# A change to a kernel

A Trainium2 kernel in raw Bass. Each change is traced through the code before it is run; then its result is given, and at the end why.

## The inputs

From the reference program:

~~~python
kernel_name = 'mk_prb_d2_jaxref_r8_1374e3'
~~~

The reference program's inputs, by name, type and shape:

~~~text
L0_attn_x: float32 [32, 256, 128]
L0_attn_W_qkv: float32 [128, 384]
L0_attn_W_out: float32 [128, 128]
L0_ffn_router_w: float32 [64, 128]
L0_ffn_e_bias: float32 [64]
L0_ffn_Wg: float32 [64, 128, 64]
L0_ffn_Wu: float32 [64, 128, 64]
L0_ffn_Wd: float32 [64, 64, 128]
L0_ffn_SWg: float32 [128, 128]
L0_ffn_SWu: float32 [128, 128]
L0_ffn_SWd: float32 [128, 128]
L1_attn_Wq: float32 [128, 128]
L1_attn_bq: float32 [128]
L1_attn_Wk: float32 [128, 128]
L1_attn_bk: float32 [128]
L1_attn_Wv: float32 [128, 128]
L1_attn_bv: float32 [128]
L1_attn_Wm1: float32 [256, 128]
L1_attn_bm1: float32 [128]
L1_attn_Wm2: float32 [128, 128]
L1_attn_bm2: float32 [128]
L1_attn_Wo: float32 [256, 128]
L1_attn_bo: float32 [128]
L1_ffn_gate_w: float32 [8, 128]
L1_ffn_w1: float32 [8, 256, 128]
L1_ffn_w2: float32 [8, 128, 256]
L1_ffn_w3: float32 [8, 256, 128]
~~~

## The kernel

This version passes the check below. Parts that the changes do not touch are left out, as marked.

~~~python
from contextlib import ExitStack
import concourse.bass as bass
import numpy as np
from concourse import mybir
FP32 = mybir.dt.float32
FP32R = mybir.dt.float32r
INT32 = mybir.dt.int32
ALU = mybir.AluOpType
ACT = mybir.ActivationFunctionType
AX = mybir.AxisListType.X
P = 128
SEQ = 256
TOKENS = 32 * SEQ
CHUNK = 512
ROWS = CHUNK // P
SEQS = CHUNK // SEQ
CHUNKS = TOKENS // CHUNK
HEADS, HEAD = 16, 8
ROPE_BASE = 500000.0
EXPERTS0, FF0, GROUPS0, TOP_GROUPS0, TOP0, SCALE0 = 64, 64, 8, 4, 8, 2.5
EXPERTS1, FF1, TOP1 = 8, 256, 2
WINDOW, TOP_KEYS = 4, 8
PAIRS0 = EXPERTS0 * FF0 // P
TILES0 = PAIRS0 + 1
HALVES1 = FF1 // P
PARTS1 = EXPERTS1 * HALVES1
FAR = -1.0e30
CHOSEN = -5.0e29
EPS_LN, EPS_DEN, EPS_W = 1e-5, 1e-6, 1e-20
KEYS = [(0, P), (P, SEQ)]
KEYCOLS = P + SEQ
STAGES_W = 4
RING = 4
LAG = 3
TILES_UNDER_XS, TILES_UNDER_XST, TILES_UNDER_WEIGHTS = 9, 15, 27
HBUFS = 4
COEF_TILES = 4
COEF_RING = 3
COEF_LOADS = PAIRS0 // COEF_TILES
TILES = CHUNKS * TILES0
SPARSE = CHUNKS - 1
SPARE1 = EXPERTS1 - 1
BLOCKS1 = TOP1 * SPARSE + SPARE1
REGION = SPARSE * CHUNK
SLOTS = EXPERTS1 * REGION + SPARE1 * CHUNK
SPARSE_UNITS = BLOCKS1 * HALVES1
UNITS1 = SPARSE_UNITS + PARTS1
STEPS = TILES + UNITS1 + 8
ROW1 = P + 2
COMBINE = UNITS1 - 3
COMBINED = STEPS - TILES - COMBINE
KEY0 = 1 << 17
BUFS1 = 5
XPLACES = 8
XBUFS = 3
YRING = 7
PROLOGUE_SPLITS = 22
SPLITS = TILES0 + PARTS1
ATTENTION0 = [(0, "kv0"), (1, "kv1"), (2, "kv2"), (3, "kv3"), (4, "k_rope"), (5, "q"), (6, "q_cos"), (6, "q_swap"), (7, "q_sin"), (8, "q_min"),
              (12, "feat_exp"), (13, "q_feat"), (14, "k_feat"), (16, "kvsum"), (17, "kvmask"), (18, "den"), (19, "den_inv"), (19, "num"),
              (20, "mix"), (21, "mixT")]
FINISH0 = [(3, "yT"), (4, "y_add")]
ROUTE0 = [(0, "stats0"), (2, "norm0"), (4, "xT0"), (5, "x_lo0"), (8, "logit0"), (12, "score_exp"), (13, "sigmoid0"), (16, "sigmoid1"),
          (18, "choice"), (18, "pair4"), (19, "pair2"), (20, "pair1"), (21, "gtop"), (22, "gstrike"), (23, "groups"), (24, "top8"),
          (25, "strike"), (26, "weigh"), (28, "coefT")]
ROUTE1 = [(5, "stats1"), (7, "norm1"), (8, "xT1"), (9, "x_lo1"), (10, "logit1"), (11, "top1"), (13, "gate_exp"), (23, "softmax"), (28, "select"),
          (30, "rank"), (31, "key"), (32, "first2"), (33, "slot"), (34, "send0"), (35, "send1"), (36, "send2"), (37, "send3"),
          (39, "send4"), (40, "send5"), (41, "send6"), (42, "send7")]
ROUTE1_LAST = [(5, "stats1"), (7, "norm1"), (8, "xT1"), (9, "x_lo1"), (10, "logit1"), (11, "top1"), (13, "gate_exp"), (14, "softmax"), (15, "select"),
               (17, "rank"), (18, "key"), (19, "first2"), (20, "slot"), (20, "table"), (21, "send0"), (21, "send1"), (22, "send2"), (22, "send3"),
               (23, "send4"), (23, "send5"), (24, "send6"), (24, "send7")]
ROUTE1_DENSE = [(5, "stats1"), (7, "norm1"), (8, "xT1"), (9, "x_lo1"), (10, "logit1"), (11, "top1"), (13, "gate_exp"), (23, "softmax"), (28, "select"),
                (30, "gates"), (33, "gatesT")]
ATTENTION1 = [(10, "q1"), (11, "k1"), (12, "s0"), (13, "s0_mask"), (13, "s1"), (14, "s1_mask"), (15, "top"), (16, "strike0"), (17, "strike1"),
              (18, "attend_exp"), (19, "v1"), (21, "sum0"), (22, "sum1"), (23, "p0"), (24, "p1"), (24, "near"), (25, "self"), (26, "mixa"),
              (26, "add1"), (27, "mixa_add"), (27, "add2"), (28, "add3"), (29, "add4"), (31, "mixl"), (32, "mixl_add")]
PREP1 = [(28, "w1"), (29, "fold"), (30, "fold_lo"), (31, "zero")]
FIRST_ROWS = [(-5, "xsT", 0), (-4, "xs_lo", 0), (-3, "xsT", 1), (-2, "xs_lo", 1)]
TAKES = {"xT0": "x_lo0", "logit0": "score_exp", "coefT": "coefT", "kv0": "kv0", "kv1": "kv1", "kv2": "kv2", "kv3": "kv3",
         "q": "q_cos", "q_swap": "q_sin", "kvsum": "kvmask", "den": "den_inv", "num": "mix", "mixT": "mixT", "yT": "y_add", "fold": "fold_lo",
         "xT1": "x_lo1", "logit1": "top1", "rank": "key", "q1": "q1", "k1": "k1", "s0": "s0_mask", "s1": "s1_mask", "v1": "v1", "p0": "p0",
         "p1": "p1", "near": "near", "self": "add4", "mixa": "mixa_add", "mixl": "mixl_add", "xsT": "xs_lo", "ysT": "ys",
         "gatesT": "gatesT"}
def make_plan():
    plan = [[] for _ in range(STEPS)]
    prologue = []
    n = 0
    for _, what in ROUTE0:
        prologue.append((what, 0))
        if n < PROLOGUE_SPLITS:
            prologue.append(("split", n))
            n += 1
    for g in range(TILES):
        c, j = divmod(g, TILES0)
        if n < SPLITS:
            plan[g].append(("split", n))
            n += 1
        steps = [(FINISH0, c - 1)] if c > 0 else []
        steps += [(ATTENTION0, c)]
        steps += [(ROUTE0, c + 1)] if c + 1 < CHUNKS else []
        steps += [(ROUTE1 if c < SPARSE else ROUTE1_LAST, c - 1), (ATTENTION1, c - 1)] if c > 0 else [(PREP1, 0)]
        plan[g] += [(what, c - 2) for at, what in ROUTE1 if at == j + TILES0 and c > 1]
        plan[g] += [(what, key) for table, key in steps for at, what in table if at == j]
    for at, what, key in FIRST_ROWS:
        plan[TILES + at].append((what, key))
    for u, steps in enumerate(plan[TILES:]):
        t, f = divmod(u, HALVES1)
        if f == 0 and 3 <= t < BLOCKS1 + 3:
            steps += [("ys", t - 3)] + [(f"put{r}", t - 3) for r in range(ROWS)]
        if t + 2 < BLOCKS1:
            steps.append(("xs_lo" if f else "xsT", t + 2))
        if f == 1 and 2 <= t < BLOCKS1 + 2:
            steps.append(("ysT", t - 2))
        steps += [(what, CHUNKS - 1) for table in (FINISH0, ROUTE1_DENSE, ATTENTION1) for at, what in table if at == u]
        steps += [("combine", c) for c in range(COMBINED) if u == COMBINE + c]
        steps += [(what, BLOCKS1) for at, what in ((3, "ysT"), (4, "last")) if u == UNITS1 - 1 + at]
    used, count, held, free = {}, [0, 0, 0], {}, [0, 1, 2]
    for g, steps in enumerate([prologue] + plan):
        for what, key in steps:
            if what in TAKES:
                assert free, (g - 1 - TILES, what, key, held)
                b = free.pop(0)
                used[what, key] = (b, count[b])
                count[b] += 1
                held.setdefault((TAKES[what], key), []).append(b)
            free += held.pop((what, key), [])
    return prologue, plan, used
def build_program(nc, x, ffn_w, att0_w, att0_f, att0_c, e_bias, att1_w, att1_f, att1_b, att1_c, common_c, out):
    ctx = ExitStack()
    with ctx:
        def sb(name, shape, dtype=FP32, within=ctx):
            return within.enter_context(nc.sbuf_tensor(name, [P] + list(shape), dtype))
        def sem(name):
            return ctx.enter_context(nc.semaphore(name))
        def dram(name, shape, dtype=FP32):
            return nc.dram_tensor(name, tuple(shape), dtype, kind="Internal").ap()
        slots_x = dram("slots_x", [SLOTS, ROW1])
        y_kept = dram("y_kept", [TOP1 * TOKENS + BLOCKS1 * CHUNK, P])
        x1_kept = dram("x1_kept", [CHUNKS, P, CHUNK])
        coef_kept = dram("coef_kept", [CHUNKS, EXPERTS0, CHUNK])
        gates_kept = dram("gates_kept", [EXPERTS1, CHUNK])
        w_kept = dram("w_kept", [PARTS1, P, 2 * 2 * P])
        xres = sb("xres", [RING, ROWS, P])
        xnT = sb("xnT", [2, 2, CHUNK], FP32R)
        xnT1 = sb("xnT1", [2, CHUNK], FP32R)
        coef = sb("coef", [ROWS, EXPERTS0])
        coefT = sb("coefT", [CHUNK])
        coef_b = sb("coef_b", [COEF_RING, COEF_TILES, CHUNK])
        silu_h = sb("silu_h", [HBUFS, CHUNK])
        yT = sb("yT", [CHUNK])
# ... lines 151 to 157 left out
        region0, steps16, upto8, numbers, row_of = (common[:, 3 * P + a:3 * P + b] for a, b in (
            (0, 8), (8, 24), (24, 88), (88, 88 + BLOCKS1), (88 + BLOCKS1, 88 + BLOCKS1 + ROWS)))
        w_out = sb("w_out", [P])
        stats = sb("stats", [2, ROWS, 6])
        mean_var = sb("mean_var", [2, ROWS, 2])
        rstd = sb("rstd", [2, ROWS])
        shift = sb("shift", [2, ROWS])
        minus_half = sb("minus_half", [ROWS])
        c0 = sb("att0_const", [P + 4 * SEQ + HEADS])
        same_head = c0[:, 0:P]
        cosq, sinq, cosk, sink = (c0[:, P + n * SEQ:P + (n + 1) * SEQ] for n in range(4))
        head_of = c0[:, P + 4 * SEQ:]
        w0 = sb("w0", [2, 4 * P + EXPERTS0], FP32R)
        bias0 = sb("bias0", [EXPERTS0])
        kf = sb("kf", [CHUNK])
        qf = sb("qf", [CHUNK])
# ... lines 174 to 176 left out
        kv = sb("kv", [SEQS, P + HEADS])
        den_inv = sb("den_inv", [ROWS * HEADS])
        score0 = sb("score0", [ROWS * EXPERTS0])
        sfc = sb("sfc", [ROWS * EXPERTS0])
# ... lines 181 to 188 left out
        wsum0 = sb("wsum0", [ROWS])
        causal = sb("causal", [KEYCOLS])
        w1 = sb("w1", [2, 5 * P + EXPERTS1], FP32R)
        w_local = sb("w_local", [P])
        b1 = sb("b1", [6])
        b_q, b_k, b_v, b_m1, b_m2, b_o = (b1[:, n:n + 1] for n in range(6))
        best1 = sb("best1", [ROWS, 8])
        top_neg = sb("top_neg", [ROWS])
        psum1 = sb("psum1", [ROWS])
        gate = sb("gate", [ROWS, EXPERTS1])
        gtop = sb("gtop", [ROWS, 8])
        gtwo = sb("gtwo", [ROWS, 8])
        gleft = sb("gleft", [ROWS, EXPERTS1])
# ... lines 202 to 222 left out
        w_split = sb("w_split", [2, 2, 2, P], FP32R, within=early)
        raw1 = sb("raw1", [5 * P + EXPERTS1], within=early)
        f1 = sb("f1", [3 * P], within=early)
        w_m2T, w_ol, w_og = (f1[:, n * P:(n + 1) * P] for n in range(3))
        early.close()
        qT = sb("qT", [CHUNK])
# ... lines 229 to 234 left out
        ffn0 = ExitStack()
        w_gu = sb("w_gu", [TILES0, 2, 2, P], FP32R, within=ffn0)
        w_dn = sb("w_dn", [TILES0, P], within=ffn0)
        ffn0.close()
        at_rows = ExitStack()
# ... lines 240 to 245 left out
        ys = sb("ys", [BUFS1, ROWS, P])
        x1_back = sb("x1_back", [SPARSE - 6, CHUNK])
        raw0 = silu_h[:, :, :].rearrange("p a b -> p (a b)")[:, 0:4 * P + EXPERTS0]
        def bank(name):
            return ctx.enter_context(nc.psum_tensor(name, [P, CHUNK], FP32))
# ... lines 251 to 253 left out
        ps_side = [bank("ps_side0"), bank("ps_side1"), bank("ps_side2")]
        x_in = [sem(f"x_in{n}") for n in range(RING)]
        w_in = [sem(f"w_in{n}") for n in range(STAGES_W)]
        common_in, raw0_in, c0_in, w_out_in, bias0_in, w_dn_in = (sem(n) for n in ("common_in", "raw0_in", "c0_in", "w_out_in", "bias0_in", "w_dn_in"))
        raw1_in, causal_in, f1_in, b1_in = (sem(n) for n in ("raw1_in", "causal_in", "f1_in", "b1_in"))
        w_kept_out = [sem("w_kept_out0"), sem("w_kept_out1")]
        zero_out, x1_out, gates_out, gates_in, x1_in, stored = (sem(n) for n in ("zero_out", "x1_out", "gates_out", "gates_in", "x1_in", "stored"))
# ... lines 261 to 266 left out
        dve_h1, dve_h = (sem(n) for n in ("dve_h1", "dve_h"))
        coef_out, coef_in = sem("coef_out"), [sem(f"coef_in{n}") for n in range(COEF_RING)]
        act_whi, dve_wlo = sem("act_whi"), sem("dve_wlo")
        side_done = [sem(f"side_done{n}") for n in range(3)]
# ... lines 271 to 283 left out
        dve_own = sem("dve_own")
        prologue, plan, used = make_plan()
        def done(what, key):
            b, n = used[what, key]
            return side_done[b], n + 1
        def read(what, key):
            b, n = used[what, key]
            return side_read[b], n + 1
        def wait_bank(eng, what, key):
            b, n = used[what, key]
            if n > 0:
                eng.wait_ge(side_read[b], n)
            return ps_side[b]
        def side_bank(what, key):
            return ps_side[used[what, key][0]]
        def f32(ap):
            return ap.bitcast(FP32)
        def seqs(ap):
            return ap.rearrange("p (s t) -> p s t", s=SEQS)
        def sent_all(eng, c):
            eng.wait_ge(sent[c % 2], 16 * TOP1 * ROWS * (c // 2 + 1))
        def x1_at(c):
            if c < SPARSE - 6:
                return x1_back[:, c]
            if c < SPARSE - 2:
                return coef_b[:, 2, c - SPARSE + 6]
            return (kf, qf)[c - SPARSE + 2][:, :]
        def by_row(ap):
            return ap.rearrange("p (r e) -> p r e", r=ROWS)
        def flat(ap):
            return ap.rearrange("p r d -> p (r d)")
        def tile_of(g):
            return divmod(g, TILES0)
        def scaled_before(g):
            if g >= TILES:
                return CHUNKS * PAIRS0 + max(g - TILES - SPARSE_UNITS, 0)
            c, j = tile_of(g)
            return c * PAIRS0 + j
        def dense(g):
            return TILES + SPARSE_UNITS <= g < TILES + UNITS1
        def scaled(g):
            return dense(g) or g < TILES and g % TILES0 < PAIRS0
        ffn1_w = ffn_w[TILES0:]
        x_rows = x.rearrange("(c r p) d -> c p r d", r=ROWS, p=P)
        out_rows = out.rearrange("(c r p) d -> c p r d", r=ROWS, p=P)
        y_rows = y_kept[0:TOP1 * TOKENS].rearrange("(k c p r) d -> c p k (r d)", k=TOP1, c=CHUNKS, p=P)
        place = [(s, at, width) for s in range(SEQS) for at, width in KEYS]
        MIX1 = [(2 * s + n, 2 * s + v, (s, k)) for s in range(SEQS) for n, v, k in ((0, 0, 0), (1, 0, 1), (1, 1, 2))]
        def sync(eng):
            def load_weights(n):
                eng.dma_start(w_raw[:, n % STAGES_W], ffn_w[n, :, 0:2 * P].rearrange("p (k d) -> p k d", k=2)).then_inc(w_in[n % STAGES_W], 16)
            def load_x(c):
                eng.dma_start(xres[:, c % RING], x_rows[c]).then_inc(x_in[c % RING], 16)
            def clear(c):
                if c == 0:
                    eng.wait_ge(pool_clear, 2)
                    eng.dma_start(slots_x[EXPERTS1 * REGION:].rearrange("(p m r) d -> p m (r d)", p=P, m=SPARE1),
                                  flat(empty).unsqueeze(1).to_broadcast([P, SPARE1, ROWS * ROW1])).then_inc(zero_out, 16)
                rows = slots_x[0:EXPERTS1 * REGION].rearrange("(e c p r) d -> c p e (r d)", e=EXPERTS1, c=SPARSE, p=P)[c]
                eng.wait_ge(zero_out, 16 * (c + 1))
                eng.dma_start(rows, flat(empty).unsqueeze(1).to_broadcast([P, EXPERTS1, ROWS * ROW1])).then_inc(zero_out, 16)
            load_x(0)
            eng.dma_start(common[:, :], common_c).then_inc(common_in, 16)
            eng.dma_start(raw0, att0_w).then_inc(raw0_in, 16)
            eng.dma_start(c0[:, :], att0_c).then_inc(c0_in, 16)
            eng.dma_start(w_out[:, :], att0_f).then_inc(w_out_in, 16)
            eng.dma_start(bias0[:, :], e_bias.partition_broadcast(P)).then_inc(bias0_in, 16)
            for n in range(STAGES_W):
                load_weights(n)
            eng.dma_start(w_dn[:, :], ffn_w[0:TILES0, :, 2 * P:].rearrange("n p d -> p n d")).then_inc(w_dn_in, 16)
            for c in range(1, RING):
                load_x(c)
            eng.dma_start(raw1[:, :], att1_w).then_inc(raw1_in, 16)
            eng.dma_start(causal[:, :], att1_c).then_inc(causal_in, 16)
            eng.dma_start(f1[:, :], att1_f).then_inc(f1_in, 16)
            eng.dma_start(b1[:, :], att1_b).then_inc(b1_in, 16)
            def keep_coef(c):
                eng.wait_ge(*read("coefT", c))
                eng.dma_start(coef_kept[c], coefT[0:EXPERTS0, :]).then_inc(coef_out, 16)
                eng.wait_ge(coef_out, 16 * (c + 1))
            def load_coef(c, k):
                q = c * COEF_LOADS + k
                if q >= COEF_RING:
                    eng.wait_ge(dve_h, COEF_TILES * (q - COEF_RING + 1))
                rows = coef_kept[c].rearrange("(t h) n -> h t n", h=2)
                for h in range(2):
                    eng.dma_start(coef_b[h * FF0:(h + 1) * FF0, q % COEF_RING],
                                  rows[h, k * COEF_TILES:(k + 1) * COEF_TILES].partition_broadcast(FF0)).then_inc(coef_in[q % COEF_RING], 16)
            loaded = 0
            early_splits = sum(what == "split" for what, _ in prologue)
            for n in range(SPLITS):
                eng.wait_ge(dve_wlo, n + 1)
                if n + STAGES_W < SPLITS:
                    load_weights(n + STAGES_W)
                if n >= TILES0:
                    k = n - TILES0
                    eng.dma_start(w_kept[k].rearrange("p (a b d) -> p a b d", a=2, b=2), f32(w_split[:, k % 2])).then_inc(w_kept_out[k % 2], 16)
                if n == early_splits - 1:
                    keep_coef(0)
                while n >= early_splits - 1 and loaded < COEF_LOADS and n - early_splits >= COEF_TILES * (loaded - COEF_RING + 1) + 1:
                    load_coef(0, loaded)
                    loaded += 1
            assert loaded == COEF_LOADS
            clear(0)
            def keep_x1(c):
                eng.wait_ge(*read("mixl", c))
                eng.dma_start(x1_kept[c], flat(xres[:, c % RING])).then_inc(x1_out, 16)
            def load_x1(c):
                eng.dma_start(x1_at(c), x1_kept[c]).then_inc(x1_in, 16)
            def load_y(c):
                if c >= YRING:
                    eng.wait_ge(dve_out, c - YRING + 1)
                eng.dma_start(y_back[:, c % YRING], y_rows[c]).then_inc(y_in[c % YRING], 16)
            def store_out(c):
                eng.wait_ge(dve_out, c + 1)
                eng.dma_start(out_rows[c], x1_at(c).rearrange("p (r d) -> p r d", r=ROWS)).then_inc(stored, 16)
            for c in range(1, CHUNKS):
                keep_coef(c)
                load_coef(c, 0)
                if c >= 2:
                    keep_x1(c - 2)
                    if c - 2 + RING < CHUNKS:
                        eng.wait_ge(x1_out, 16 * (c - 1))
                        load_x(c - 2 + RING)
                for k in range(1, COEF_LOADS):
                    load_coef(c, k)
                    if k == COEF_RING and c < SPARSE:
                        clear(c)
            eng.wait_ge(dve_table, 1)
            for k in range(2):
                eng.wait_ge(w_kept_out[k], 16 * PARTS1 // 2)
            eng.wait_ge(pe_up, (CHUNKS - 1) * TILES0 + TILES_UNDER_XS)
            sent_all(eng, SPARSE - 2)
            sent_all(eng, SPARSE - 1)
            load_rows(eng, 0)
            load_rows(eng, 1)
            eng.wait_ge(pe_up, (CHUNKS - 1) * TILES0 + TILES_UNDER_WEIGHTS)
            for t in range(BUFS1):
                load_weights1(eng, t)
                if t + 2 <= BUFS1:
                    load_rows(eng, t + 2)
            keep_x1(SPARSE - 1)
            for t in range(BLOCKS1 + EXPERTS1 - BUFS1):
                if t + BUFS1 + 1 < BLOCKS1:
                    load_rows(eng, t + BUFS1 + 1)
                load_weights1(eng, t + BUFS1)
                if t == 1:
                    eng.wait_ge(pe_down, TILES)
                    eng.wait_ge(dve_h, CHUNKS * PAIRS0)
                    eng.wait_ge(x1_out, 16 * SPARSE)
                if 1 <= t <= SPARSE:
                    load_x1(t - 1)
                if t == 19:
                    eng.wait_ge(*read("gatesT", CHUNKS - 1))
                    eng.dma_start(gates_kept, coefT[0:EXPERTS1, :]).then_inc(gates_out, 16)
                if t == 20:
                    eng.wait_ge(gates_out, 16)
                    for q in range(2):
                        eng.dma_start(coef_b[:, q], gates_kept[q * COEF_TILES:(q + 1) * COEF_TILES].partition_broadcast(P)).then_inc(gates_in, 16)
            eng.wait_ge(pe_up, TILES + SPARSE_UNITS)
            for b in range(XPLACES):
                eng.wait_ge(landed[b], 16 * ROWS * len(range(b, BLOCKS1, XPLACES)))
            for c in range(YRING):
                load_y(c)
            for c in range(SPARSE):
                store_out(c)
                if c + YRING < SPARSE:
                    load_y(c + YRING)
                if c == SPARSE - 4:
                    eng.wait_ge(dve_last, 1)
                    eng.dma_start(out_rows[CHUNKS - 1], xres[:, (CHUNKS - 1) % RING]).then_inc(stored, 16)
            eng.wait_ge(stored, 16 * CHUNKS)
        def load_rows(eng, t):
            if t >= XPLACES:
                eng.wait_ge(landed[t % XPLACES], 16 * ROWS * (t // XPLACES))
            row = eng.value_load(block_row[0:1, t:t + 1], min_val=0, max_val=SLOTS - CHUNK)
            eng.dma_start(flat(xs[:, t % XPLACES]), slots_x[bass.ds(row, CHUNK)].rearrange("(p r) d -> p (r d)", p=P)).then_inc(xs_in[t % XPLACES], 16)
        def load_weights1(eng, t):
            if t >= BUFS1:
                eng.wait_ge(pe_down, TILES + HALVES1 * (t - BUFS1 + 1))
            if t < BLOCKS1:
                part = eng.value_load(block_w[0:1, t:t + 1], min_val=0, max_val=PARTS1 - HALVES1)
                mine = bass.ds(part, HALVES1)
            else:
                mine = slice(HALVES1 * (t - BLOCKS1), HALVES1 * (t - BLOCKS1 + 1))
            eng.dma_start(f32(w_block[:, t % BUFS1]).rearrange("p h a b d -> p h (a b d)"),
                          w_kept[mine].rearrange("h p d -> p h d")).then_inc(wb_in[t % BUFS1], 16)
            eng.dma_start(w_down[:, t % BUFS1], ffn1_w[mine, :, 2 * P:].rearrange("h p d -> p h d")).then_inc(wd_in[t % BUFS1], 16)
        def tensor(eng):
            def mm3(dst, w, m, start=True, stop=True):
                eng.matmul(dst, w[0], m[0], start=start, stop=False)
                eng.matmul(dst, w[1], m[0], start=False, stop=False)
                return eng.matmul(dst, w[0], m[1], start=False, stop=stop)
            def halves(key):
                return xnT[:, key % 2, 0], xnT[:, key % 2, 1]
            def halves1():
                return xnT1[:, 0], xnT1[:, 1]
            def row(both, r):
                return tuple(h[:, r * P:(r + 1) * P] for h in both)
            def w0_part(lo, hi):
                return w0[:, 0, lo:hi], w0[:, 1, lo:hi]
            def w1_part(n):
                return w1[:, 0, n * P:(n + 1) * P], w1[:, 1, n * P:(n + 1) * P]
            def transposes(ps, rows, n=ROWS):
                for r in range(n):
                    ins = eng.transpose(ps[:, r * P:(r + 1) * P], rows[:, r * P:(r + 1) * P], ident)
                return ins
            def first_products(g):
                c, j = tile_of(g)
                gu = w_gu[:, j]
                eng.wait_ge(*read("xT0", c))
                if c == 0:
                    eng.wait_ge(dve_wlo, j + 1)
                if g >= 2:
                    eng.wait_ge(act_silu, g - 1)
                mm3(ps_gate[g % 2][:, :], (gu[:, 0, 0], gu[:, 0, 1]), halves(c)).then_inc(pe_gate)
                if g >= 2:
                    eng.wait_ge(dve_h1, g - 1)
                mm3(ps_up[g % 2][:, :], (gu[:, 1, 0], gu[:, 1, 1]), halves(c)).then_inc(pe_up)
            def h_ready(g):
                if scaled(g):
                    eng.wait_ge(dve_h, scaled_before(g) + 1)
                else:
                    eng.wait_ge(dve_h1, g + 1)
            def last_products(g):
                c, j = tile_of(g)
                last = j == TILES0 - 1
                if last:
                    eng.wait_ge(*read("mixT", c))
                    eng.wait_ge(w_out_in, 16)
                    eng.matmul(ps_y[:, :], w_out[:, :], mix_a[:, :], start=False, stop=False).then_inc(pe_mix)
                h_ready(g)
                if g == 0:
                    eng.wait_ge(w_dn_in, 16)
                if j == 0 and c > 0:
                    eng.wait_ge(act_y, c)
                eng.matmul(ps_y[:, :], w_dn[:, j], silu_h[:, g % HBUFS], start=j == 0, stop=last).then_inc(pe_down)
            def first_of_unit(u):
                g = TILES + u
                t, f = divmod(u, HALVES1)
                w = w_block[:, t % BUFS1, f]
                if dense(g):
                    xt = halves1()
                    eng.wait_ge(*read("xT1", CHUNKS - 1))
                else:
                    xt = xsT[:, t % XBUFS, 0], xsT[:, t % XBUFS, 1]
                    eng.wait_ge(*read("xsT", t))
# ... lines 531 to 535 left out
            def last_of_unit(u):
                g = TILES + u
                t, f = divmod(u, HALVES1)
                h_ready(g)
                eng.wait_ge(wd_in[t % BUFS1], 16 * (t // BUFS1 + 1))
                first, last = (u == SPARSE_UNITS, u == UNITS1 - 1) if dense(g) else (f == 0, f == HALVES1 - 1)
                if first:
                    eng.wait_ge(act_y, CHUNKS + t)
                eng.matmul(ps_y[:, :], w_down[:, t % BUFS1, f], silu_h[:, g % HBUFS], start=first, stop=last).then_inc(pe_down)
            def step(what, key):
                if what in TAKES:
                    ps = wait_bank(eng, what, key)
                    signal = side_done[used[what, key][0]]
                if what == "xT0":
                    eng.wait_ge(common_in, 16)
                    eng.wait_ge(act_norm[0], key + 1)
                    transposes(ps, rows0).then_inc(signal)
                elif what == "xT1":
# ... lines 554 to 556 left out
                    ins.then_inc(signal)
                elif what == "logit0":
                    eng.wait_ge(*read("xT0", key))
                    eng.wait_ge(dve_w0, 1)
                    for r in range(ROWS):
                        ins = mm3(ps[:, r * EXPERTS0:(r + 1) * EXPERTS0], row(halves(key), r), w0_part(4 * P, 4 * P + EXPERTS0))
                    ins.then_inc(signal)
                elif what == "coefT":
                    eng.wait_ge(coef_rows, key + 1)
                    for r in range(ROWS):
# ... lines 567 to 571 left out
                elif what in ("kv0", "kv1", "kv2", "kv3"):
                    eng.wait_ge(*read("xT0", key))
                    mm3(ps[:, 0:2 * P], row(halves(key), int(what[2])), w0_part(2 * P, 4 * P)).then_inc(signal)
                elif what == "q":
# ... lines 576 to 578 left out
                elif what == "kvsum":
                    eng.wait_ge(dve_const, 1)
                    eng.wait_ge(*read("kv3", key))
                    eng.wait_ge(*read("kv2", key))
                    eng.wait_ge(dve_kfeat, key + 1)
                    for s in range(SEQS):
# ... lines 585 to 588 left out
                elif what == "den":
                    eng.wait_ge(*read("kvsum", key))
                    eng.wait_ge(pool_qfeat, key + 1)
                    for r in range(ROWS):
# ... lines 593 to 601 left out
                elif what == "fold":
                    eng.wait_ge(dve_w1, 1)
                    eng.wait_ge(f1_in, 16)
                    eng.wait_ge(b1_in, 16)
                    eng.matmul(ps[:, 0:P], w_m2T, w_ol, start=True, stop=True)
                    eng.matmul(ps[:, P:2 * P], raw1[:, 2 * P:3 * P], w_og, start=True, stop=True)
# ... lines 608 to 688 left out
        def vector(eng):
            own = [0]
            def keep(ins):
                own[0] += 1
                ins.then_inc(dve_own)
            def wait_own():
                eng.wait_ge(dve_own, own[0])
            def times_coef(g):
                if scaled(g):
                    s = g % HBUFS
                    q, k = divmod(scaled_before(g), COEF_TILES)
                    eng.wait_ge(dve_h1, g + 1)
                    if dense(g):
                        eng.wait_ge(gates_in, 2 * 16)
                        q, k = divmod((g - TILES - SPARSE_UNITS) // HALVES1, COEF_TILES)
                    elif k == 0:
                        eng.wait_ge(coef_in[q % COEF_RING], 2 * 16 * (q // COEF_RING + 1))
                    eng.tensor_tensor(silu_h[:, s], coef_b[:, q % COEF_RING, k], silu_h[:, s], ALU.mult).then_inc(dve_h)
            def times_up(g):
                s = g % HBUFS
                eng.wait_ge(act_silu, g + 1)
                eng.wait_ge(pe_up, g + 1)
                eng.tensor_tensor(silu_h[:, s], ps_up[g % 2][:, :], silu_h[:, s], ALU.mult).then_inc(dve_h1)
            def layer_stats(layer, c):
                for r in range(ROWS):
                    ins = eng.bn_stats(stats[:, layer, r], xres[:, c % RING, r])
                keep(ins)
                wait_own()
                for r in range(ROWS):
                    ins = eng.bn_aggr(mean_var[:, layer, r], stats[:, layer, r])
                keep(ins)
                wait_own()
                eng.tensor_scalar(rstd[:, layer], mean_var[:, layer, :, 1], EPS_LN, None, ALU.add)
                eng.tensor_scalar(shift[:, layer], mean_var[:, layer, :, 0], -1.0, None, ALU.mult).then_inc(dve_var[layer])
            def step(what, key):
# ... lines 724 to 734 left out
                elif what == "stats0":
                    eng.wait_ge(x_in[c % RING], 16 * (c // RING + 1))
                    layer_stats(0, c)
                elif what == "stats1":
                    eng.wait_ge(*read("yT", c))
                    layer_stats(1, c)
                elif what == "x_lo0":
                    eng.wait_ge(act_xhi[0], c + 1)
                    eng.tensor_tensor(xnT[:, c % 2, 1], side_bank("xT0", c)[:, :], f32(xnT[:, c % 2, 0]), ALU.subtract).then_inc(read("xT0", c)[0])
                elif what == "x_lo1":
                    eng.wait_ge(act_xhi[1], c + 1)
                    eng.tensor_tensor(xnT1[:, 1], side_bank("xT1", c)[:, :], f32(xnT1[:, 0]), ALU.subtract).then_inc(read("xT1", c)[0])
                elif what == "sigmoid0":
                    eng.wait_ge(*read("logit0", c))
                    keep(eng.tensor_scalar(score0[:, :], score0[:, :], 1.0, None, ALU.add))
                    wait_own()
# ... lines 751 to 755 left out
                elif what == "choice":
                    eng.wait_ge(bias0_in, 16)
                    wait_own()
                    keep(eng.tensor_tensor(by_row(sfc[:, :]), by_row(score0[:, :]),
# ... lines 760 to 765 left out
                elif what == "pair2":
                    wait_own()
                    if c > 0:
                        eng.wait_ge(*done("coefT", c - 1))
                    eng.tensor_tensor(hi2[:, :, :], hi4[:, :, 0:2], hi4[:, :, 2:4], ALU.max)
                    eng.tensor_tensor(mi2[:, :, :], hi4[:, :, 0:2], hi4[:, :, 2:4], ALU.min)
# ... lines 772 to 826 left out
                elif what in ("kv0", "kv1", "kv2", "kv3"):
# ... lines 828 to 830 left out
                    if r == 0 and c == 0:
                        eng.wait_ge(c0_in, 16)
                    elif r == 0:
                        eng.wait_ge(*done("mixT", c - 1))
                    eng.tensor_tensor(kf[:, r * P:(r + 1) * P], ps[:, 0:P], cosk[:, half:half + P], ALU.mult)
                    k_in, sin_in, k_out = (ap.rearrange("p (h t d) -> p h t d", h=HEADS, t=2) for ap in (
# ... lines 837 to 844 left out
                elif what == "q_sin":
                    eng.wait_ge(*done("q_swap", c))
                    eng.wait_ge(pool_krope, c + 1)
                    eng.tensor_tensor(seqs(tmp0[:, :]), seqs(side_bank("q_swap", c)[:, :]), sinq.unsqueeze(1).to_broadcast([P, SEQS, SEQ]),
                                      ALU.mult).then_inc(read("q_swap", c)[0])
                elif what == "k_feat":
                    eng.wait_ge(act_kexp, c + 1)
                    eng.scalar_tensor_tensor(kf[:, :], kf[:, :], 0.0, k_low[:, :], ALU.max, ALU.add).then_inc(dve_kfeat)
                elif what == "kvmask":
                    ps = side_bank("kvsum", c)
                    by_key = ps[:, 0:SEQS * (P + 1)].rearrange("p (s d) -> p s d", s=SEQS)
                    eng.wait_ge(*done("kvsum", c))
                    eng.tensor_tensor(kv[:, :, 0:P], by_key[:, :, 0:P], same_head.unsqueeze(1).to_broadcast([P, SEQS, P]), ALU.mult)
                    for s in range(SEQS):
                        ins = eng.tensor_scalar(kv[:, s, P:], head_of, by_key[:, s, P:], None, ALU.mult)
                    ins.then_inc(read("kvsum", c)[0])
                elif what == "den_inv":
                    eng.wait_ge(*done("den", c))
                    eng.tensor_scalar(den_inv[:, :], side_bank("den", c)[:, 0:ROWS * HEADS], EPS_DEN, None, ALU.max).then_inc(read("den", c)[0])
                    eng.wait_ge(*read("den", c))
                    keep(eng.reciprocal(den_inv[:, :], den_inv[:, :]))
                elif what == "mix":
                    by_head = [P, ROWS * HEADS, HEAD]
                    eng.wait_ge(*done("num", c))
                    wait_own()
                    eng.tensor_tensor(mix_rows[:, :].rearrange("p (h d) -> p h d", d=HEAD), side_bank("num", c)[:, :].rearrange("p (h d) -> p h d", d=HEAD),
                                      den_inv[:, :].unsqueeze(2).to_broadcast(by_head), ALU.mult).then_inc(read("num", c)[0])
                    eng.wait_ge(*read("num", c))
                    eng.sem_inc(dve_mix, 1)
                elif what == "y_add":
                    eng.wait_ge(*done("yT", c))
                    eng.tensor_tensor(flat(xres[:, c % RING]), side_bank("yT", c)[:, :], flat(xres[:, c % RING]), ALU.add).then_inc(read("yT", c)[0])
                elif what == "w1":
                    eng.wait_ge(act_w1, 1)
                    eng.tensor_tensor(w1[:, 1], raw1[:, :], f32(w1[:, 0]), ALU.subtract).then_inc(dve_w1)
                elif what == "fold_lo":
                    ps = side_bank("fold", 0)
# ... lines 882 to 959 left out
                elif what in ("s0_mask", "s1_mask"):
# ... lines 961 to 964 left out
                    eng.wait_ge(*done(what[:2], c))
                    eng.wait_ge(causal_in, 16)
                    if c > 0:
                        eng.wait_ge(*done("mixa", c - 1))
                    eng.tensor_tensor(scores[:, s], side_bank(what[:2], c)[:, 0:KEYCOLS], causal[:, :], ALU.add).then_inc(read(what[:2], c)[0])
                elif what == "top":
                    eng.wait_ge(*read("s0", c))
# ... lines 972 to 991 left out
                elif what in ("add1", "add2", "add3", "add4"):
# ... lines 993 to 1003 left out
                    ins = eng.tensor_tensor(seqs(msg[:, slot]), seqs(side_bank("self", c)[:, :]), near[:, :, WINDOW - k:WINDOW - k + SEQ], ALU.add)
                    ins.then_inc(read("self", c)[0] if k == WINDOW else dve_add)
                elif what == "mixa_add":
                    ps = side_bank("mixa", c)
# ... lines 1008 to 1015 left out
                elif what == "mixl_add":
                    eng.wait_ge(*done("mixl", c))
                    eng.wait_ge(*read("mixa", c))
                    eng.tensor_tensor(flat(xres[:, c % RING]), side_bank("mixl", c)[:, :], flat(xres[:, c % RING]), ALU.add).then_inc(read("mixl", c)[0])
                elif what == "table":
                    by_block = [P, BLOCKS1, EXPERTS1]
                    eng.wait_ge(*read("rank", SPARSE - 1))
                    keep(eng.tensor_tensor(left[:, :], region0, left[:, :], ALU.subtract))
                    wait_own()
# ... lines 1025 to 1072 left out
            def combine(c):
                if c == 0:
                    eng.wait_ge(x1_in, 16 * SPARSE)
                eng.wait_ge(y_in[c % YRING], 16 * (c // YRING + 1))
                keep(eng.tensor_tensor(x1_at(c), y_back[:, c % YRING, 0], x1_at(c), ALU.add))
                wait_own()
                eng.tensor_tensor(x1_at(c), y_back[:, c % YRING, 1], x1_at(c), ALU.add).then_inc(dve_out)
# ... lines 1080 to 1098 left out
        def scalar(eng):
            def silu(g):
                s = g % HBUFS
                if g >= HBUFS:
                    eng.wait_ge(pe_down, g - HBUFS + 1)
                else:
                    eng.wait_ge(dve_w0, 1)
                eng.wait_ge(pe_gate, g + 1)
                eng.activation(silu_h[:, s], ps_gate[g % 2][:, :], ACT.Silu).then_inc(act_silu)
            def y_out(c):
                if c > 0:
                    eng.wait_ge(*done("yT", c - 1))
                eng.wait_ge(pe_down, (c + 1) * TILES0)
                eng.copy(yT[:, :], ps_y[:, :]).then_inc(act_y)
            def ys_out_of_bank(t):
                eng.wait_ge(*(done("ysT", t - 1) if t > 0 else done("yT", CHUNKS - 1)))
                eng.wait_ge(pe_down, TILES + (HALVES1 * (t + 1) if t < BLOCKS1 else UNITS1))
                eng.activation(yT[:, :], ps_y[:, :], ACT.Identity, bias=b_o).then_inc(act_y)
            def layer_norm(layer, c):
                rows = rows0[:, :].rearrange("p (r d) -> p r d", r=ROWS) if layer == 0 else rows1[:, c % 2, :, 0:P]
                eng.wait_ge(pool_rstd[layer], 2 * (c + 1))
                for r in range(ROWS):
                    ins = eng.activation(rows[:, r], xres[:, c % RING, r], ACT.Identity, bias=shift[:, layer, r:r + 1],
                                         scale=rstd[:, layer, r:r + 1])
                ins.then_inc(act_norm[layer])
            def step(what, key):
# ... lines 1125 to 1136 left out
                elif what == "norm0":
                    if c > 0:
                        eng.wait_ge(*done("xT0", c - 1))
                    layer_norm(0, c)
                elif what == "norm1":
# ... lines 1142 to 1146 left out
                elif what == "xT0":
                    eng.wait_ge(*done("xT0", c))
                    if c >= 2:
                        eng.wait_ge(pe_up, (c - 1) * TILES0)
                    eng.copy(xnT[:, c % 2, 0], side_bank("xT0", c)[:, :]).then_inc(act_xhi[0])
                elif what == "xT1":
                    eng.wait_ge(*done("xT1", c))
# ... lines 1154 to 1157 left out
                elif what == "score_exp":
                    eng.wait_ge(*done("logit0", c))
                    if c > 0:
                        eng.wait_ge(coef_rows, c)
                    eng.activation(score0[:, :], side_bank("logit0", c)[:, 0:ROWS * EXPERTS0], ACT.Exp, scale=-1.0).then_inc(read("logit0", c)[0])
                elif what == "coefT":
                    eng.wait_ge(*done("coefT", c))
                    if c > 0:
                        eng.wait_ge(coef_out, 16 * c)
                    eng.copy(coefT[0:EXPERTS0, :], side_bank("coefT", c)[0:EXPERTS0, :]).then_inc(read("coefT", c)[0])
                elif what in ("kv0", "kv1", "kv2", "kv3"):
                    r = int(what[2])
# ... lines 1170 to 1179 left out
                elif what == "mixT":
                    eng.wait_ge(*done("mixT", c))
                    eng.copy(mix_a[:, :], side_bank("mixT", c)[:, :]).then_inc(read("mixT", c)[0])
                elif what == "gatesT":
                    eng.wait_ge(*done("gatesT", c))
                    eng.wait_ge(coef_out, 16 * CHUNKS)
                    eng.copy(coefT[0:EXPERTS1, :], side_bank("gatesT", c)[0:EXPERTS1, :]).then_inc(read("gatesT", c)[0])
                elif what == "w1":
                    eng.wait_ge(raw1_in, 16)
                    eng.copy(w1[:, 0], raw1[:, :]).then_inc(act_w1)
                elif what == "fold":
                    ps = side_bank("fold", 0)
# ... lines 1192 to 1197 left out
                elif what == "q1":
                    eng.wait_ge(*done("q1", c))
                    if c == 0:
                        for k in range(2):
                            eng.wait_ge(w_kept_out[k], 16 * PARTS1 // 2)
                    eng.wait_ge(b1_in, 16)
                    eng.activation(qT[:, :], side_bank("q1", c)[:, :], ACT.Identity, bias=b_q).then_inc(read("q1", c)[0])
                elif what == "k1":
# ... lines 1206 to 1233 left out
                elif what == "xsT":
                    eng.wait_ge(*done("xsT", key))
                    if key < XBUFS:
                        eng.wait_ge(pe_up, (CHUNKS - 1) * TILES0 + TILES_UNDER_XST)
                    else:
                        eng.wait_ge(pe_up, TILES + HALVES1 * (key - XBUFS + 1))
# ... lines 1240 to 1257 left out
        def gpsimd(eng):
            def step(what, key, g=0):
# ... lines 1260 to 1276 left out
                elif what == "q_sin":
                    eng.wait_ge(*read("q", c))
                    eng.wait_ge(*read("q_swap", c))
                    eng.tensor_tensor(qf[:, :], qf[:, :], tmp0[:, :], ALU.add).then_inc(pool_qrope)
                elif what == "q_min":
# ... lines 1282 to 1327 left out
        def _(eng):
            sync(eng)
        @block.tensor
        def _(eng):
            tensor(eng)
        @block.vector
        def _(eng):
            vector(eng)
        @block.scalar
        def _(eng):
            scalar(eng)
        @block.gpsimd
        def _(eng):
            gpsimd(eng)
def shape_constants():
# ... lines 1343 to 1355 left out
    angle = np.tile(np.concatenate([freqs, freqs], 1), (1, HEADS))
# ... lines 1357 to 1366 left out
def kernel(**inputs):
# ... lines 1368 to 1371 left out
    common_c, att0_c, att1_c = shape_constants()
    pairs = EXPERTS0 * FF0 // P
    def paired(w):
        return w.reshape(pairs, 2, P, FF0).transpose(0, 2, 1, 3).reshape(pairs, P, P)
    tiles0 = cat([paired(a["L0_ffn_Wg"]), paired(a["L0_ffn_Wu"]), a["L0_ffn_Wd"].reshape(pairs, P, P)], 2)
    shared = cat([a["L0_ffn_SWg"], a["L0_ffn_SWu"], a["L0_ffn_SWd"]], 1)[None]
    def halves(w):
        return w.reshape(PARTS1, P, P).transpose(0, 2, 1)
    down1 = a["L1_ffn_w2"].reshape(EXPERTS1, P, 2, P).transpose(0, 2, 3, 1).reshape(PARTS1, P, P)
    tiles1 = cat([halves(a["L1_ffn_w1"]), halves(a["L1_ffn_w3"]), down1], 2)
    ffn_w = cat([tiles0, shared, tiles1], 0)
# ... lines 1383 to 1386 left out
    att1_w = cat([a["L1_attn_Wq"], a["L1_attn_Wk"], a["L1_attn_Wv"].T, wm1[:P], wm1[P:], a["L1_ffn_gate_w"].T], 1)
    att1_f = cat([a["L1_attn_Wm2"].T, wo[:P], wo[P:]], 1)
    att1_b = np.stack([a[f"L1_attn_{n}"] for n in ("bq", "bk", "bv", "bm1", "bm2", "bo")], 1)
# ... lines 1390 to 1396 left out
    args = [nc.dram_tensor(f"in_{k}", v.shape, mybir.dt.from_np(v.dtype), kind="ExternalInput").ap() for k, v in arrays.items()]
    out = nc.dram_tensor("out", (TOKENS, P), FP32, kind="ExternalOutput").ap()
# ... lines 1399 to 1402 left out
~~~

## The check

Each version is built for the chip and then run in the instruction-level simulator with its race detector on. The run must end, and the outputs must be finite and agree with the reference within bounds. A version can fail by a data race, a semaphore race, a deadlock, NaN or inf, wrong values, a read of memory that it has not written, or a refusal by the build. The simulator fills memory that was never written with NaN and refuses most reads of bytes that still belong to an earlier tile.

## Change 1, to the kernel above

~~~diff
--- before.py
+++ after.py
@@ -54,7 +54,6 @@
 XPLACES = 8
 XBUFS = 3
 YRING = 7
-PROLOGUE_SPLITS = 22
 SPLITS = TILES0 + PARTS1
 ATTENTION0 = [(0, "kv0"), (1, "kv1"), (2, "kv2"), (3, "kv3"), (4, "k_rope"), (5, "q"), (6, "q_cos"), (6, "q_swap"), (7, "q_sin"), (8, "q_min"),
               (12, "feat_exp"), (13, "q_feat"), (14, "k_feat"), (16, "kvsum"), (17, "kvmask"), (18, "den"), (19, "den_inv"), (19, "num"),
@@ -76,6 +75,11 @@
               (26, "add1"), (27, "mixa_add"), (27, "add2"), (28, "add3"), (29, "add4"), (31, "mixl"), (32, "mixl_add")]
 PREP1 = [(28, "w1"), (29, "fold"), (30, "fold_lo"), (31, "zero")]
 FIRST_ROWS = [(-5, "xsT", 0), (-4, "xs_lo", 0), (-3, "xsT", 1), (-2, "xs_lo", 1)]
+PROLOGUE = ["stats0", "norm0", "split", "xT0", "split", "x_lo0", "split", "logit0", "kv0", "kv1", "kv2", "split", "kv3", "score_exp", "split",
+            "sigmoid0", "k_rope", "q", "split", "sigmoid1", "q_cos", "q_swap", "choice", "q_sin", "q_min", "split", "pair4", "pair2", "split", "pair1",
+            "feat_exp", "split", "gtop", "q_feat", "split", "gstrike", "groups", "k_feat", "split", "top8", "kvsum", "split", "strike", "kvmask",
+            "split", "weigh", "coefT", "split", "den", "den_inv", "num", "mix", "mixT"]
+TWO_SPLITS = (1, 3, 6, 7, 9, 10, 11)
 TAKES = {"xT0": "x_lo0", "logit0": "score_exp", "coefT": "coefT", "kv0": "kv0", "kv1": "kv1", "kv2": "kv2", "kv3": "kv3",
          "q": "q_cos", "q_swap": "q_sin", "kvsum": "kvmask", "den": "den_inv", "num": "mix", "mixT": "mixT", "yT": "y_add", "fold": "fold_lo",
          "xT1": "x_lo1", "logit1": "top1", "rank": "key", "q1": "q1", "k1": "k1", "s0": "s0_mask", "s1": "s1_mask", "v1": "v1", "p0": "p0",
@@ -85,18 +89,20 @@
     plan = [[] for _ in range(STEPS)]
     prologue = []
     n = 0
-    for _, what in ROUTE0:
-        prologue.append((what, 0))
-        if n < PROLOGUE_SPLITS:
-            prologue.append(("split", n))
+    for what in PROLOGUE:
+        if what == "split":
+            prologue.append((what, n))
             n += 1
+        else:
+            prologue.append((what, 0))
     for g in range(TILES):
         c, j = divmod(g, TILES0)
-        if n < SPLITS:
-            plan[g].append(("split", n))
-            n += 1
+        for _ in range(2 if g in TWO_SPLITS else 1):
+            if n < SPLITS:
+                plan[g].append(("split", n))
+                n += 1
         steps = [(FINISH0, c - 1)] if c > 0 else []
-        steps += [(ATTENTION0, c)]
+        steps += [(ATTENTION0, c)] if c > 0 else []
         steps += [(ROUTE0, c + 1)] if c + 1 < CHUNKS else []
         steps += [(ROUTE1 if c < SPARSE else ROUTE1_LAST, c - 1), (ATTENTION1, c - 1)] if c > 0 else [(PREP1, 0)]
         plan[g] += [(what, c - 2) for at, what in ROUTE1 if at == j + TILES0 and c > 1]
@@ -345,18 +351,25 @@
             load_x(0)
             eng.dma_start(common[:, :], common_c).then_inc(common_in, 16)
             eng.dma_start(raw0, att0_w).then_inc(raw0_in, 16)
-            eng.dma_start(c0[:, :], att0_c).then_inc(c0_in, 16)
-            eng.dma_start(w_out[:, :], att0_f).then_inc(w_out_in, 16)
-            eng.dma_start(bias0[:, :], e_bias.partition_broadcast(P)).then_inc(bias0_in, 16)
             for n in range(STAGES_W):
                 load_weights(n)
-            eng.dma_start(w_dn[:, :], ffn_w[0:TILES0, :, 2 * P:].rearrange("n p d -> p n d")).then_inc(w_dn_in, 16)
-            for c in range(1, RING):
-                load_x(c)
-            eng.dma_start(raw1[:, :], att1_w).then_inc(raw1_in, 16)
-            eng.dma_start(causal[:, :], att1_c).then_inc(causal_in, 16)
-            eng.dma_start(f1[:, :], att1_f).then_inc(f1_in, 16)
-            eng.dma_start(b1[:, :], att1_b).then_inc(b1_in, 16)
+            eng.dma_start(c0[:, :], att0_c).then_inc(c0_in, 16)
+            eng.dma_start(bias0[:, :], e_bias.partition_broadcast(P)).then_inc(bias0_in, 16)
+            def load_rest(n):
+                if n == 3:
+                    eng.dma_start(w_out[:, :], att0_f).then_inc(w_out_in, 16)
+                    load_x(1)
+                elif n == 7:
+                    eng.dma_start(w_dn[:, :], ffn_w[0:TILES0, :, 2 * P:].rearrange("n p d -> p n d")).then_inc(w_dn_in, 16)
+                elif n == 16:
+                    eng.dma_start(raw1[:, :], att1_w).then_inc(raw1_in, 16)
+                    eng.dma_start(f1[:, :], att1_f).then_inc(f1_in, 16)
+                    eng.dma_start(b1[:, :], att1_b).then_inc(b1_in, 16)
+                elif n == 20:
+                    load_x(2)
+                elif n == 28:
+                    eng.dma_start(causal[:, :], att1_c).then_inc(causal_in, 16)
+                    load_x(3)
             def keep_coef(c):
                 eng.wait_ge(*read("coefT", c))
                 eng.dma_start(coef_kept[c], coefT[0:EXPERTS0, :]).then_inc(coef_out, 16)
@@ -375,6 +388,7 @@
                 eng.wait_ge(dve_wlo, n + 1)
                 if n + STAGES_W < SPLITS:
                     load_weights(n + STAGES_W)
+                load_rest(n)
                 if n >= TILES0:
                     k = n - TILES0
                     eng.dma_start(w_kept[k].rearrange("p (a b d) -> p a b d", a=2, b=2), f32(w_split[:, k % 2])).then_inc(w_kept_out[k % 2], 16)
@@ -384,7 +398,6 @@
                     load_coef(0, loaded)
                     loaded += 1
             assert loaded == COEF_LOADS
-            clear(0)
             def keep_x1(c):
                 eng.wait_ge(*read("mixl", c))
                 eng.dma_start(x1_kept[c], flat(xres[:, c % RING])).then_inc(x1_out, 16)
@@ -407,7 +420,9 @@
                         load_x(c - 2 + RING)
                 for k in range(1, COEF_LOADS):
                     load_coef(c, k)
-                    if k == COEF_RING and c < SPARSE:
+                    if k == COEF_RING and c == 1:
+                        clear(0)
+                    if k == COEF_RING + (2 if c == 1 else 0) and c < SPARSE:
                         clear(c)
             eng.wait_ge(dve_table, 1)
             for k in range(2):
~~~

### Trace

1. Hunks in diff order.
 - `PROLOGUE_SPLITS` is removed.
 - `PROLOGUE` and `TWO_SPLITS` are added. The prologue now carries the attention steps of chunk 0, using side banks 0 to 2, kf, qf, kv and mix_a.
 - `make_plan` takes splits from the list, gives some tiles two splits, and omits `ATTENTION0` for c = 0.
 - `sync` reorders its loads: c0 and bias0 follow the four weight stages, while w_out, w_dn, x 1 to 3, raw1, f1, b1 and causal move into `load_rest(n)`.
 - `load_rest(n)` is called after `load_weights(n + STAGES_W)`.
 - `clear(0)` moves into c = 1 at k = 3, and `clear(1)` moves to k = 5.

2. Side banks over the prologue, starting from free = [0,1,2].
 - xT0 takes 0, and x_lo0 returns it, giving [1,2,0]. logit0 takes 1.
 - kv0 takes 2, kv1 takes 0, kv2 takes 2 and kv3 takes 0. Each is released at its own step, since `TAKES` maps kv0 to "kv0".
 - score_exp returns 1, giving [2,0,1]. q takes 2 and q_cos returns it. q_swap takes 0 and q_sin returns it.
 - kvsum, coefT, den, num and mixT each find a free bank.
 - PE at kv2 waits in `wait_bank` for the readers of kv0, which stand earlier in the shared order. `assert free` does not fire, and no cycle appears here.

3. Do the attention steps find their inputs in the prologue?
 - kv0 waits `read("xT0", 0)`. The weights w0 are complete because logit0, earlier on PE, waits `dve_w0`.
 - DVE's kv0 waits `c0_in`, and choice waits `bias0_in`. Both DMAs are issued before any wait in sync.
 - mix waits `done("num", c)`.
 - The last tile waits `read("mixT", c)` and `w_out_in`. w_out is issued at n = 3, long before tile 32.
 - Scratch in the omitted step bodies cannot be traced.

4. Moved loads.
 - x 1 is issued at n = 3. stats0 for chunk 1 runs at g = 0 and waits `x_in[1] >= 16`.
 - w_dn is issued at n = 7, and PE waits `w_dn_in` at g == 0.
 - raw1, f1 and b1 are issued at n = 16. Their readers at g = 28 and 29 wait `raw1_in`, `f1_in` and `b1_in`.
 - x 2 is issued at n = 20, x 3 and causal at n = 28. Their readers wait `x_in` and `causal_in`.
 - Each byte keeps its semaphore.

5. Clears. At c = 1, clear(0) raises zero_out to 32, and clear(1) waits `16 * (c + 1)` = 32. For c = 2, the wait is 48, reached after clear(1). Chunk 0's sends begin at j = 34 of ROUTE1, that is chunk 2, j = 1. Sync reaches k = 5 of chunk 1 after dve_h = 4*(13-3+1) = 44. That is well before the sends and does not depend on them. The wait inside the send step is left out.

6. Split numbering. `PROLOGUE` holds 14 splits, 0 to 13, so `early_splits` = 14. SPLITS = 33 + 16 = 49.
 - g0: 14; g1: 15, 16; g2: 17; g3: 18, 19; g4: 20; g5: 21.
 - g6: 22, 23; g7: 24, 25; g8: 26; g9: 27, 28; g10: 29, 30; g11: 31, 32.
 - g12: 33; g13: 34; g14: 35; g15: 36; g19: 40; g27: 48.
 - PE needs split j before tile j, and this supply is always ahead of that.

7. The coefficient loads inside the split loop. Condition: `n - early_splits >= COEF_TILES * (loaded - COEF_RING + 1) + 1`, so n - 14 >= 4*(loaded - 2) + 1.
 - loaded 0 and 1 pass at n = 13, just after `keep_coef(0)`. That waits for coefT's reader, which ACT runs before split 13.
 - loaded 2 passes at n = 15. None of these waits on dve_h.
 - loaded 3 passes at n = 19 and waits dve_h >= 4.
 - loaded 4 passes at n = 23 and waits 8.
 - loaded 5 passes at n = 27 and waits 12.
 - loaded 6 passes at n = 31 and waits 16.
 - loaded 7 passes at n = 35 and waits 20.

8. Does a blocked sync queue starve a split on which those products depend? At trip n, sync has issued weights only up to n + 4, because `load_weights(n + STAGES_W)` for the next trip comes after the `while`.
 - Blocked at n = 19, weights exist up to 23. Split 24 is at g7, and dve_h 4 needs tile 3. Four steps of room.
 - Blocked at n = 23, weights exist up to 27. Split 28 is at g9 and tile 7 is needed. Two steps of room.
 - Blocked at n = 27, weights exist up to 31. Split 32 is at g11 and dve_h 12 needs `times_coef(11)`. No room.
 - Blocked at n = 31, split 36 is at g15 and tile 15 is needed. No room.
 - Blocked at n = 35, split 40 is at g19 and tile 19 is needed. No room.

9. The same sums on the passing kernel: 19 route steps, hence 19 early splits, one split per tile. loaded = 5 passes at n = 32 with weights up to 36. Split 37 is at g18 and tile 11 is needed, so by the weight loads alone seven steps were free. The seven doubled splits before g12 consume exactly that room, because the condition counts n as if one split belonged to one tile.

10. The cycle at g = 11. Split 32 needs weight load 32. Load 32 follows sync's wait for dve_h = 12 in program order. The twelfth increment comes from `times_coef(11)` on DVE, which follows `wait_ge(dve_h1, 12)`, hence `times_up(11)` and `silu(11)`. If DVE or ACT takes the steps of plan[11] before tile 11's product is complete, each waits on the other for ever. It escapes only if silu(11), times_up(11) and times_coef(11) all precede the plan steps of g = 11.

11. Which order holds? The driving loops of `vector` and `scalar` are left out. The printed condition gives a hint. In the passing kernel, sync finished split n at g = n - early and then wanted coefficients through tile g - 2. That fits a product trailing its tile by a step. PE's LAG of 3 leaves room for this trailing. `times_coef` opens with a wait on DVE's own `dve_h1`, which also suits work placed between it and `times_up`. With such a lag, dve_h stands at 11 or less when split 32 is met.

12. Ranking. Banks, inputs, moved loads and clears close on printed waits. The open fault is the loop between load 32, split 32 and dve_h 12, first met at g = 11. It depends on the unseen order inside a DVE and ACT step, and most plausible orders close the cycle. The forecast is a hang, with real doubt because the deciding loop is not printed.

Verdict before the run: it deadlocks (chance of passing: 38 in 100).

### Result

The version deadlocked.

~~~text
DeadlockException: Deadlock detected!
simulate(): machine quiescent with 24 timeline(s) still parked — deadlock:
  Core 0: ACT waits for SP, SP waits for DVE, DVE waits for ACT.
  Core 0: ACT is stuck at I-20022 (TensorCopy, kernel.py:1146): w_in0 (Sem104) is 128 and 
~~~

## Trying a fix

Steps 8 and 10 found this cycle. The w_in0 line is ACT's and is cut before its target. With four stages, 128 means eight loads, 0 to 28, so split 32 lacks load 32, which SP holds behind dve_h 12. Coefficient loads must follow each split's actual tile.

~~~diff
--- before.py
+++ after.py
@@ -385,4 +385,5 @@
             loaded = 0
             early_splits = sum(what == "split" for what, _ in prologue)
+            split_at = {key: g for g, steps in enumerate(plan) for what, key in steps if what == "split"}
             for n in range(SPLITS):
                 eng.wait_ge(dve_wlo, n + 1)
@@ -395,5 +396,5 @@
                 if n == early_splits - 1:
                     keep_coef(0)
-                while n >= early_splits - 1 and loaded < COEF_LOADS and n - early_splits >= COEF_TILES * (loaded - COEF_RING + 1) + 1:
+                while n >= early_splits - 1 and loaded < COEF_LOADS and split_at.get(n, -1) >= COEF_TILES * (loaded - COEF_RING + 1) + 1:
                     load_coef(0, loaded)
                     loaded += 1
~~~

Loads 3 to 7 now follow splits 21, 27, 34, 38 and 42, at tiles 5, 9, 13, 17 and 21. The wait for dve_h 8 permits weights through 31; split 32 is at tile 11 and tile 7 is needed. Later stops leave more room, and w_split's two stores still leave split n + 2 available. All eight loads fit within 49 splits. The remaining risk is a second fault in left-out scratch use or in the moved clears. Chance of passing: 84 in 100.

The patched version passed the check.

The run confirms that the deadlock is gone and that no second fault stops the check; the patched version was not run on a chip. The patch cures the fault and keeps the moved loads, clears and doubled splits. It gives up earlier issue of coefficient loads 3 to 7. The remark on `w_split`'s two stores rests on left-out lines, and no run tested the moved clears alone.

## Why change 1 failed

The deciding rule comes from the code: an in-order queue must not wait for a product whose issue needs a load behind that wait. One split per tile protected these lines before the change, since the distance from `early_splits` was then the tile number. A chip would hang too: the Trainium skill's page on debugging hangs lists unsatisfiable semaphore waits as a cause.

The trace in hindsight. Steps 7, 8 and 10 decided it and hold. Step 11 rested on left-out driving loops and guessed that products trail the plan steps; the reported ring of ACT, SP and DVE settles that the escaping order did not occur, while the exact trailing distance stays unseen. Step 8's later tight places, n = 31 and n = 35, were never reached by the failing version, and the patched version moves those loads to n = 38 and n = 42. Step 12 claimed too much in saying that inputs and clears close on printed waits: steps 3 and 5 had left the scratch use and the wait inside the send step untraced. Those omitted bodies caused no failure in the patched version.

To carry over. When work items are redistributed over loop steps, recompute every condition that turns an item number into a step number, and check which loads stand behind each wait on an in-order issuing queue.
